# A change to a kernel

A Trainium2 kernel in raw Bass for eight cores. Each change is traced through the code before it is run; then its result is given, and at the end why.

## The inputs

From the reference program:

~~~python
kernel_name = 'mk_seq_postln_d1_jaxref_1024_0453b4'
def setup_inputs(seed: int = 0):
    np.random.seed(seed)
    _w = jnp.asarray
    def _L0_attn_setup():
        import jax, jax.numpy as jnp
        import numpy as np
        D_MODEL = 1024
        N_HEADS = 16
        D_LATENT = 256
        HEAD_DIM = D_MODEL // N_HEADS
        def apply_rope(x):
            B, T, H, D = x.shape
            inv_freq = 1.0 / 10000.0 ** (jnp.arange(0, D, 2, dtype=jnp.float32) / D)
            t = jnp.arange(T, dtype=jnp.float32)
            freqs = t[:, None] * inv_freq[None, :]
            sin_f = jnp.sin(freqs)[None, :, None, :]
            cos_f = jnp.cos(freqs)[None, :, None, :]
            x1, x2 = jnp.split(x, 2, axis=-1)
            return jnp.concatenate([x1 * cos_f - x2 * sin_f, x1 * sin_f + x2 * cos_f], axis=-1)
        key = jax.random.key(seed)
        ks = jax.random.split(key, 10)
        B, T = (4, 4096)
        s = lambda fan_in: 1.0 / np.sqrt(fan_in)
        return {'x': jax.random.normal(ks[0], (B, T, D_MODEL), dtype=jnp.float32), 'Wq': jax.random.normal(ks[1], (D_MODEL, D_MODEL), dtype=jnp.float32) * s(D_MODEL), 'bq': jnp.zeros((D_MODEL,), jnp.float32), 'Wdown': jax.random.normal(ks[2], (D_MODEL, D_LATENT), dtype=jnp.float32) * s(D_MODEL), 'bdown': jnp.zeros((D_LATENT,), jnp.float32), 'Wup': jax.random.normal(ks[3], (D_LATENT, 2 * D_MODEL), dtype=jnp.float32) * s(D_LATENT), 'bup': jnp.zeros((2 * D_MODEL,), jnp.float32), 'Wout': jax.random.normal(ks[4], (D_MODEL, D_MODEL), dtype=jnp.float32) * s(D_MODEL), 'bout': jnp.zeros((D_MODEL,), jnp.float32)}
    _L0_attn_in = _L0_attn_setup()
    def _L0_ffn_setup():
        import jax, jax.numpy as jnp
        import numpy as np
        DIM = 1024
        HIDDEN = 3072
        SCALE = 1.0 / 127.0
        def _dequant(w_int, dtype):
            return w_int.astype(dtype) * jnp.asarray(SCALE, dtype)
        key = jax.random.key(seed)
        k_x, k_g, k_u, k_d = jax.random.split(key, 4)
        x = jax.random.normal(k_x, (4, 2048, DIM), dtype=jnp.float32)
        w_gate = jax.random.randint(k_g, (HIDDEN, DIM), -127, 128, dtype=jnp.int32)
        w_up = jax.random.randint(k_u, (HIDDEN, DIM), -127, 128, dtype=jnp.int32)
        w_down = jax.random.randint(k_d, (DIM, HIDDEN), -127, 128, dtype=jnp.int32)
        return {'x': x, 'w_gate': w_gate, 'w_up': w_up, 'w_down': w_down}
    _L0_ffn_in = _L0_ffn_setup()
    _d = {
        "L0_attn_x": _L0_attn_in["x"],
        "L0_attn_Wq": _L0_attn_in["Wq"],
        "L0_attn_bq": _L0_attn_in["bq"],
        "L0_attn_Wdown": _L0_attn_in["Wdown"],
        "L0_attn_bdown": _L0_attn_in["bdown"],
        "L0_attn_Wup": _L0_attn_in["Wup"],
        "L0_attn_bup": _L0_attn_in["bup"],
        "L0_attn_Wout": _L0_attn_in["Wout"],
        "L0_attn_bout": _L0_attn_in["bout"],
        "L0_ffn_w_gate": _L0_ffn_in["w_gate"],
        "L0_ffn_w_up": _L0_ffn_in["w_up"],
        "L0_ffn_w_down": _L0_ffn_in["w_down"],
    }
    _x0 = _d["L0_attn_x"]
    _d["L0_attn_x"] = jax.random.normal(jax.random.fold_in(jax.random.key(seed), 1), (4, 8192, 1024), dtype=_x0.dtype)
    del _x0
    return _d
~~~

## The kernel

This version passes the check below. Parts that the changes do not touch are left out, as marked.

~~~python
# ... lines 1 to 4 stand in the diff
from concourse.bass_utils import run_bass_kernel_spmd
F32 = mybir.dt.float32
BF16 = mybir.dt.bfloat16
I32 = mybir.dt.int32
U16 = mybir.dt.uint16
AF = mybir.ActivationFunctionType
ALU = mybir.AluOpType
AX = mybir.AxisListType
NCORES = 8
D = 1024
NH = 16
HD = 64
DL = 256
FF = 3072
TPC = 4096
ST = 512
NST = TPC // ST
XC = D // 128
NCH = TPC // 128
MT = FF // 128
EPS = 1e-5
SCL_FF = 1.0 / (127.0 * 127.0)
EXP_SET = "natural_log_exp_and_others"
SILU_SET = "silu_and_others"
HPOS = ([16, 17, 18, 19] + [12, 13] + [20, 21, 22, 23] + [14, 15] + [8, 9, 10, 11] +
        [0, 1, 2, 3] + [4, 5, 6, 7])
HALVES = [
    ([("lat", 0, 0), ("lat", 1, 0)], [("q", 0, 0), ("v", 0, 0), ("v", 0, 1)]),
    ([("q", 1, 0), ("v", 1, 0), ("v", 1, 1)], [("q", 2, 0), ("q", 3, 0)]),
    ([("q", 4, 0), ("k", 0, 0), ("k", 1, 0)],
     [("v", 2, 0), ("q", 5, 0), ("k", 2, 0), ("v", 2, 1), ("k", 3, 0)]),
# ... lines 36 to 58 stand in the diff
    x_d = nc.dram_tensor("x", [TPC, D], F32, kind="ExternalInput")
    wq_d = nc.dram_tensor("wq", [128, 8192], F32, kind="ExternalInput")
    wdl_d = nc.dram_tensor("wdl", [128, 2048], F32, kind="ExternalInput")
    wupk_d = nc.dram_tensor("wupk", [128, 2048], F32, kind="ExternalInput")
    wupv_d = nc.dram_tensor("wupv", [128, 2048], F32, kind="ExternalInput")
    wout_d = nc.dram_tensor("wout", [128, 8192], F32, kind="ExternalInput")
    wg_d = nc.dram_tensor("wg", [128, 24576], I32, kind="ExternalInput")
    wu_d = nc.dram_tensor("wu", [128, 24576], I32, kind="ExternalInput")
    wdn_d = nc.dram_tensor("wdn", [128, 24576], I32, kind="ExternalInput")
    bias_d = nc.dram_tensor("bias", [128, 48], F32, kind="ExternalInput")
    bv_d = nc.dram_tensor("bv", [128, D], F32, kind="ExternalInput")
    bout_d = nc.dram_tensor("bout", [128, D], F32, kind="ExternalInput")
    id_d = nc.dram_tensor("idm", [128, 128], F32, kind="ExternalInput")
    y_d = nc.dram_tensor("y", [TPC, D], F32, kind="ExternalOutput")
    v_s = nc.dram_tensor("v_s", [NCH, 128, D], BF16)
    x1_s = nc.dram_tensor("x1_s", [TPC, D], BF16)
    x1t_s = nc.dram_tensor("x1t_s", [NST, 128, 4 * D], BF16)
    ctx = contextlib.ExitStack()
    E = ctx.enter_context
    with ctx:
# ... lines 79 to 84 left out
        wdl = sb("wdl", U0 + 16384, 2048, BF16)
        wupk = sb("wupk", U0 + 20480, 2048, BF16)
        wupv = sb("wupv", U0 + 24576, 2048, BF16)
        xT = [sb(f"xT{i}", U0 + 28672 + 8192 * i, 4096, BF16) for i in range(2)]
        lat = sb("lat", U0 + 45056, 1024, BF16)
# ... lines 90 to 103 left out
        V = [sb(f"V{i}", O0 + 12288 + 2048 * i, 1024, BF16) for i in range(2)]
        PT = [sb(f"PT{i}", O0 + 16384 + 4096 * i, 2048, BF16) for i in range(2)]
        avn = [sb(f"avn{i}", O0 + 24576 + 2048 * i, 1024, BF16) for i in range(2)]
        x1 = [sb(f"x1_{i}", O0 + 28672 + 2048 * i, 1024, BF16) for i in range(2)]
        x1t = [sb(f"x1t{i}", O0 + 32768 + 2048 * i, 1024, BF16) for i in range(2)]
        bout = sb("bout_sb", O0 + 36864, 1024, F32)
# ... lines 110 to 116 left out
        rc = sb("rc", O0 + 47744, 16, F32)
        rc2 = sb("rc2", O0 + 47808, 32, F32)
        T0 = O0 + 51200
        st6 = [sb(f"st6_{i}", T0 + 64 * i, 12, F32) for i in range(2)]
        mv = [sb(f"mv{i}", T0 + 128 + 32 * i, 2, F32) for i in range(2)]
        rstd = [sb(f"rstd{i}", T0 + 192 + 32 * i, 1, F32) for i in range(2)]
        nmb = [sb(f"nmb{i}", T0 + 256 + 32 * i, 1, F32) for i in range(2)]
        vep = sb("vep", T0 + 320, 1, F32)
        bvt = sb("bvt", T0 + 384, 1024, F32)
        h = sb("h", O0, 12288, BF16)
        x1Tb1 = sb("x1Tb1", O0 + 24576, 4096, BF16)
        x1k = [sb(f"x1k{i}", O0 + 32768 + 2048 * i, 1024, BF16) for i in range(2)]
        r2 = [sb(f"r2_{i}", O0 + 36864 + 4096 * i, 1024, F32) for i in range(3)]
# ... lines 130 to 135 stand in the diff
        PR = [E(nc.psum_tensor(f"PR{i}", [128, 512], F32)) for i in range(3)]
        X = E(nc.psum_tensor("X", [128, 512], F32))
# ... lines 138 to 144 stand in the diff
        d_wg = sem("d_wg")
        d_wu = [sem(f"d_wu{k}") for k in range(8)]
        d_wdn = [sem(f"d_wdn{k}") for k in range(8)]
        d_xp = [sem(f"d_xp{k}") for k in range(4)]
        d_xk = [sem(f"d_xk{i}") for i in range(3)]
        d_vs, d_v = [sem("d_vs0"), sem("d_vs1")], [sem("d_v0"), sem("d_v1")]
        d_x1, d_x1t = [sem("d_x10"), sem("d_x11")], [sem("d_x1t0"), sem("d_x1t1")]
        d_x1T, d_x1k = [sem("d_x1T0"), sem("d_x1T1")], [sem("d_x1k0"), sem("d_x1k1")]
        d_y = [sem(f"d_y{i}") for i in range(3)]
        p_pr, p_s, p_av, p_wo, p_t = (sem("p_pr"), sem("p_s"), sem("p_av"), sem("p_wo"),
                                      sem("p_t"))
        p_g, p_u, p_dn = sem("p_g"), sem("p_u"), sem("p_dn")
        a_pr, a_s, a_ex, a_av, a_t = (sem("a_pr"), sem("a_s"), sem("a_ex"), sem("a_av"),
                                      sem("a_t"))
        a_sil, a_y = sem("a_sil"), sem("a_y")
        v_z, v_odd = sem("v_z"), sem("v_odd")
        v_pr, v_cp, v_mx, v_sum, v_rc, v_pt = (
            sem("v_pr"), sem("v_cp"), sem("v_mx"), sem("v_sum"), sem("v_rc"), sem("v_pt"))
        v_wo, v_bn, v_mv = sem("v_wo"), sem("v_bn"), sem("v_mv")
        v_h, v_r2, v_bn2, v_mv2 = sem("v_h"), sem("v_r2"), sem("v_bn2"), sem("v_mv2")
        g_xb, g_sub, g_p, g_rs, g_st = (sem("g_xb"), sem("g_sub"), sem("g_p"), sem("g_rs"),
# ... lines 166 to 200 stand in the diff
                        pe.wait_ge(d_wq[a], 16)
                        x3 = x[:, :].rearrange("p (c k f t) -> p c f k t", c=8, k=4, f=2)
                        for e in range(2):
                            for c in range(8):
                                o = a * 1024 + c * 128 + e * 64
                                for hf in range(2):
                                    mm = pe.matmul(
                                        PR[n % 3][64 * hf:64 * hf + 64, 256 * e:256 * e + 256],
                                        wq[:, o:o + 64], x3[:, c, hf],
# ... lines 210 to 216 stand in the diff
                                o = a * 256 + c * 128 + e * 64
                                for hf in range(2):
                                    mm = pe.matmul(
                                        PR[n % 3][64 * hf:64 * hf + 64, 256 * e:256 * e + 256],
                                        wupk[:, o:o + 64], l3[:, c, hf],
# ... lines 222 to 237 stand in the diff
                    if c >= 3:
                        pe.wait_ge(a_av, c - 2)
                    if c >= 4:
                        pe.wait_ge(v_wo, 2 * (c - 3))
                    for g in range(8):
                        col = ck * 1024 + g * 128
                        for hf in range(2):
                            o = ((g // 4) * 2 + hf) * 512 + (g % 4) * 128
                            mm = pe.matmul(S[:, o:o + 128],
                                           Q[st % 2][64 * hf:64 * hf + 64, col:col + 128],
                                           K[st % 2][64 * hf:64 * hf + 64, col:col + 128],
                                           start=True, stop=True)
                    mm.then_inc(p_s, 1)
                def weigh_values(c):
                    pe.wait_ge(v_pt, 4 * (c + 1))
                    pe.wait_ge(d_v[c % 2], 16 * (c // 2 + 1))
# ... lines 254 to 258 left out
                    for g in range(8):
                        for hf in range(2):
                            b = ((g // 4) * 2 + hf) * 4 + g % 4
                            n = hf * 8 + g
                            mm = pe.matmul(S[64 * hf:64 * hf + 64, g * 128:(g + 1) * 128],
                                           V[c % 2][:, n * 64:(n + 1) * 64],
                                           PT[c % 2][:, b * 128:(b + 1) * 128],
                                           start=True, stop=True)
                    mm.then_inc(p_av, 1)
                def project_out(c):
# ... lines 269 to 275 left out
                    for hf in range(2):
                        for j in range(8):
                            mm = pe.matmul(S[:, 1024 + hf * 512:1536 + hf * 512],
# ... lines 279 to 281 left out
                        mm.then_inc(p_wo, 1)
                def turn(c):
                    pe.wait_ge(g_x1, c + 1)
                    if c >= 1:
                        pe.wait_ge(a_t, c)
                    if c == 0:
                        pe.wait_ge(d_id, 16)
                    xo = X[:, :].bitcast(BF16)
                    for j in range(8):
                        mm = pe.transpose(xo[:, j * 128:(j + 1) * 128],
                                          x1[c % 2][:, j * 128:(j + 1) * 128], ident[:, :])
                    mm.then_inc(p_t, 1)
                def gate_up(n):
                    st, m = n // MT, n % MT
                    x = x1Tb[st % 2][:, :].rearrange("p (k j t) -> p k j t", k=4, j=8)
                    if m == 0:
# ... lines 298 to 305 stand in the diff
                        mm = pe.matmul(PR[2 * n % 3][:, :],
                                       wg[:, m * 1024 + j * 128:m * 1024 + (j + 1) * 128],
                                       x[:, :, j, :], start=(j == 0), stop=(j == 7))
                    mm.then_inc(p_g, 1)
                    if st == 0 and m % 3 == 0:
                        pe.wait_ge(d_wu[m // 3], 48)
                    if n >= 1:
                        pe.wait_ge(a_sil, n)
                    for j in range(8):
                        mm = pe.matmul(PR[(2 * n + 1) % 3][:, :],
                                       wu[:, m * 1024 + j * 128:m * 1024 + (j + 1) * 128],
                                       x[:, :, j, :], start=(j == 0), stop=(j == 7))
                    mm.then_inc(p_u, 1)
                KORD = list(range(9, MT)) + list(range(9))
                def down(n):
                    t, hf = n // 2 % 4, n % 2
                    if n == 0:
                        pe.wait_ge(a_av, NCH)
                        pe.wait_ge(v_wo, 2 * NCH)
                    if n >= 4:
                        pe.wait_ge(v_r2, n - 3)
                    for j, k in enumerate(KORD):
                        if n == 0 and k % 3 == 0:
                            pe.wait_ge(d_wdn[k // 3], 48)
                        if n % 8 == 0:
                            pe.wait_ge(v_h, MT * (n // 8) + max(KORD[:j + 1]) + 1)
                        o = HPOS[k] * 512 + t * 128
                        mm = pe.matmul(DB[n % 4], h[:, o:o + 128],
# ... lines 334 to 343 stand in the diff
                        weigh_values(i - 2)
                    if i >= 3:
                        project_out(i - 3)
                    for u in then:
                        project(*u)
                    if i >= 4:
                        turn(i - 4)
                weigh_values(NCH - 2)
                project_out(NCH - 3)
                gate_up(0)
                turn(NCH - 4)
                weigh_values(NCH - 1)
# ... lines 356 to 364 left out
                for st in range(NST):
# ... lines 366 to 370 left out
            def _(act):
                def evict(n, st, kind, a, b):
                    src = PR[n % 3]
                    act.wait_ge(p_pr, n + 1)
                    if kind == "lat":
                        act.activation(lat[:, a * 512:(a + 1) * 512], src[:, :], AF.Identity,
                                       bias=bdl[:, a:a + 1]).then_inc(a_pr, 1)
                    else:
                        dst, bs = (Q, bq) if kind == "q" else (K, bk)
# ... lines 380 to 385 left out
                        op.then_inc(a_pr, 1)
# ... lines 387 to 400 left out
                def collect(c):
                    act.wait_ge(p_av, c + 1)
# ... lines 403 to 416 left out
                    act.activation(x1t[c % 2][:, :], X[:, :].bitcast(BF16),
                                   AF.Copy).then_inc(a_t, 1)
                def finish_tile(n):
                    act.wait_ge(g_st2, n + 1)
                    act.activation(r2[n % 3][:, :], r2[n % 3][:, :], AF.Identity,
                                   bias=nmb[n % 2][:, :], scale=rstd[n % 2][:, :]
                                   ).then_inc(a_y, 1)
                def silu(n):
                    act.wait_ge(p_g, n + 1)
                    if n >= 2:
                        act.wait_ge(v_h, n - 1)
                    act.activation(sil[n % 2][:, :], PR[2 * n % 3][:, :], AF.Silu,
# ... lines 429 to 440 stand in the diff
                    if i >= 5:
                        turned(i - 5)
# ... lines 443 to 449 stand in the diff
                collect(NCH - 2)
                silu(0)
                turned(NCH - 4)
                collect(NCH - 1)
                silu(1)
                turned(NCH - 3)
                silu(2)
                turned(NCH - 2)
                silu(3)
                silu(4)
                turned(NCH - 1)
                for st in range(NST):
                    for m in range(5 if st == 0 else 0, MT):
                        silu(MT * st + m)
                    for n in range(max(4 * st - 1, 0), 4 * st + 3):
                        finish_tile(n)
                finish_tile(4 * NST - 1)
            @blk.vector
            def _(ve):
                def evict(n, st, kind, a, b):
# ... lines 470 to 478 stand in the diff
                    dst, bs = (Q, bq) if kind == "q" else (K, bk)
                    o = dst[st % 2][:, :].rearrange("p (n g t) -> p g n t", g=16, t=2)
                    b2 = bs[:, 2 * a:2 * a + 2].unsqueeze(2).unsqueeze(3)
                    ve.tensor_tensor(o[:, 2 * a:2 * a + 2],
                                     PR[n % 3][:, :].rearrange("p (g n t) -> p g n t", g=2, t=2),
                                     b2.broadcast_to([128, 2, 128, 2]), ALU.add).then_inc(v_pr, 1)
                def pick_odd(c, b):
                    i_ = S[32 * b:32 * b + 32, :].rearrange("p (n b g t) -> p n b g t",
                                                            b=4, g=16, t=2)
                    o = Sc[c % 2][32 * b:32 * b + 32, :].rearrange("p (n g) -> p n g", g=16)
                    k = odd[32 * b:32 * b + 32, :].rearrange("p (n g) -> p n g", g=16)
                    ve.wait_ge(a_s, 4 * c + b + 1)
# ... lines 491 to 506 left out
                def turn(c, b):
                    if b == 0:
                        ve.wait_ge(g_p, c + 1)
                        if c >= 2:
                            ve.wait_ge(p_av, c - 1)
# ... lines 512 to 528 left out
                    for hf in range(2):
                        ve.wait_ge(v_wo, 2 * c + hf + 1)
                        ve.bn_stats(st6[0][:, 6 * hf:6 * hf + 6],
                                    x[:, hf * 512:(hf + 1) * 512]).then_inc(v_bn, 1)
                def scale_of(c):
                    ve.wait_ge(v_bn, 2 * (c + 1))
                    if c >= 2:
                        ve.wait_ge(g_st, c - 1)
                    ve.bn_aggr(mv[c % 2][:, :], st6[0][:, :].rearrange("p (a b) -> p a b", b=6)
                               ).then_inc(v_mv, 1)
                ve.memset(PT[0][:, :], 0.0).then_inc(v_z, 1)
                ve.memset(PT[1][:, :], 0.0).then_inc(v_z, 1)
                ve.wait_ge(d_c, 16)
# ... lines 542 to 551 stand in the diff
                        pick_odd(i, 0)
                    if i >= 1:
                        inverse(i - 1)
                    if i >= 0:
                        for b in range(1, 4):
                            pick_odd(i, b)
                    for u in early[:1]:
                        evict(*u)
                    if i >= 0:
                        largest(i)
                    for u in early[1:]:
                        evict(*u)
                    if i >= 1:
# ... lines 565 to 574 left out
                    if i % 4 == 1:
# ... lines 576 to 578 left out
                        for u in late:
                            evict(*u)
                    else:
                        for u in late[:1]:
# ... lines 583 to 585 left out
                        for u in late[1:2]:
# ... lines 587 to 589 left out
                        for u in late[2:]:
                            evict(*u)
                def hidden(n):
# ... lines 593 to 595 left out
                    if n == 0:
                        ve.wait_ge(p_av, NCH - 1)
                    elif n == 6:
                        ve.wait_ge(p_av, NCH)
                    elif n == 12:
                        ve.wait_ge(g_x1, NCH - 2)
                    elif n == 16:
                        ve.wait_ge(g_x1, NCH - 1)
                    elif n == 20:
# ... lines 605 to 608 left out
                    ve.tensor_tensor(h[:, o:o + 512], PR[(2 * n + 1) % 3][:, :], sil[n % 2][:, :],
# ... lines 610 to 618 left out
                hidden(0)
                for hf in range(2):
                    residual(NCH - 2, hf)
                spread(NCH - 2)
                scale_of(NCH - 2)
                hidden(1)
                for hf in range(2):
                    residual(NCH - 1, hf)
                spread(NCH - 1)
                scale_of(NCH - 1)
                for st in range(NST):
                    for m in range(2 if st == 0 else 0, MT):
                        hidden(MT * st + m)
                    if st == 0:
                        ve.wait_ge(g_xb, NCH)
                        ve.wait_ge(a_ex, NCH)
                        ve.wait_ge(d_vs[1], 128 * (NCH // 2))
                    for t in range(4):
                        n = 4 * st + t
                        r = r2[n % 3]
                        ve.wait_ge(d_x1k[n % 2], 16 * (n // 2 + 1))
                        if n >= 3:
                            ve.wait_ge(d_y[n % 3], 16 * (n // 3))
                        for hf in range(2):
                            ve.wait_ge(p_dn, 2 * n + hf + 1)
                            ve.scalar_tensor_tensor(
                                r[:, hf * 512:(hf + 1) * 512], DB[(2 * n + hf) % 4], SCL_FF,
                                x1k[n % 2][:, hf * 512:(hf + 1) * 512], ALU.mult,
                                ALU.add).then_inc(v_r2, 1)
                            ve.wait_ge(v_r2, 2 * n + hf + 1)
                            if n >= 1 and hf == 0:
                                ve.wait_ge(v_mv2, n)
                            ve.bn_stats(st6[1][:, 6 * hf:6 * hf + 6],
                                        r[:, hf * 512:(hf + 1) * 512]).then_inc(v_bn2, 1)
                        ve.wait_ge(v_bn2, 2 * (n + 1))
                        if n >= 2:
                            ve.wait_ge(g_st2, n - 1)
                        ve.bn_aggr(mv[n % 2][:, :], st6[1][:, :].rearrange("p (a b) -> p a b", b=6)
                                   ).then_inc(v_mv2, 1)
# ... lines 658 to 672 stand in the diff
                            sp.wait_ge(g_x1, c - 2)
                        sp.dma_start(xk[c % 3][:, :], x_d[c * 128:(c + 1) * 128, :]
                                     ).then_inc(d_xk[c % 3], 16)
                    if 0 <= i - 4 < NCH:
                        c = i - 4
                        sp.wait_ge(g_x1, c + 1)
                        sp.dma_start(x1_s[c * 128:(c + 1) * 128, :], x1[c % 2][:, :]
                                     ).then_inc(d_x1[c % 2], 16)
                    if 0 <= i - 5 < NCH:
                        c = i - 5
# ... lines 683 to 699 stand in the diff
                        sp.dma_start(x1Tb0[:, :], x1t_s[0, :, :]).then_inc(d_x1T[0], 16)
                def residual_in(n):
                    if n >= 2:
                        sp.wait_ge(v_r2, 2 * (n - 1))
                    sp.dma_start(x1k[n % 2][:, :], x1_s[n * 128:(n + 1) * 128, :]
                                 ).then_inc(d_x1k[n % 2], 16)
                def tile_out(n):
                    sp.wait_ge(a_y, n + 1)
                    sp.dma_start(y_d[n * 128:(n + 1) * 128, :], r2[n % 3][:, :]
                                 ).then_inc(d_y[n % 3], 16)
                for b in range(2):
                    sp.wait_ge(d_x1[b], 16 * (NCH // 2))
                    sp.wait_ge(d_x1t[b], 16 * (NCH // 2))
                sp.wait_ge(p_t, NCH)
                for st in range(NST):
                    if st + 1 < NST:
                        if st:
                            sp.wait_ge(p_u, MT * st)
                        sp.dma_start(x1Tb[(st + 1) % 2][:, :], x1t_s[st + 1, :, :]
                                     ).then_inc(d_x1T[(st + 1) % 2], 16)
                    residual_in(4 * st)
                    residual_in(4 * st + 1)
                    if st:
                        tile_out(4 * st - 1)
                    for t in range(3):
                        if t < 2:
                            residual_in(4 * st + t + 2)
                        tile_out(4 * st + t)
                tile_out(4 * NST - 1)
                for b in range(3):
                    sp.wait_ge(d_y[b], 16 * ((4 * NST - b + 2) // 3))
            @blk.gpsimd
# ... lines 732 to 758 stand in the diff
                gp.wait_ge(d_bo, 16)
                def add_bias(c):
                    gp.wait_ge(d_xk[c % 3], 16 * (c // 3 + 1))
                    gp.tensor_tensor(xk[c % 3][:, :], xk[c % 3][:, :], bout[:, :],
                                     ALU.add).then_inc(g_xb, 1)
                def probs(c):
                    e4 = Eb[:, :].rearrange("p (n g) -> p n g", g=16).unsqueeze(3)
                    r4 = rc2[:, :].rearrange("p (n e) -> p n e", e=2).unsqueeze(2)
                    gp.wait_ge(v_rc, c + 1)
                    gp.tensor_tensor(rc2[:, :].rearrange("p (n e) -> p n e", e=2),
                                     rc[:, :].unsqueeze(2).broadcast_to([128, 16, 2]),
                                     par.unsqueeze(1).broadcast_to([128, 16, 2]),
                                     ALU.mult).then_inc(g_r2, 1)
# ... lines 772 to 782 left out
                                     Sc[c % 2][:, :].rearrange("p (n g) -> p n g", g=16),
                                     mx[:, :].unsqueeze(2).broadcast_to([128, 16, 16]),
                                     ALU.subtract).then_inc(g_sub, 1)
                def scale_of(c):
                    m = mv[c % 2]
                    gp.wait_ge(v_mv, c + 1)
                    if c >= 2:
                        gp.wait_ge(g_x1, c - 1)
                    gp.tensor_tensor(vep[:, :], m[:, 1:2], eps, ALU.add).then_inc(g_ve, 1)
                    gp.wait_ge(g_ve, c + 1)
                    gp.tensor_tensor(rstd[c % 2][:, :], vep[:, :], mhalf, ALU.pow).then_inc(g_rs, 1)
                    gp.wait_ge(g_rs, c + 1)
                    gp.tensor_scalar(nmb[c % 2][:, :], m[:, 0:1], rstd[c % 2][:, :], -1.0, ALU.mult,
# ... lines 796 to 801 stand in the diff
                    gp.tensor_scalar(x1[c % 2][:, :], xk[c % 3][:, :], rstd[c % 2][:, :],
                                     nmb[c % 2][:, :], ALU.mult, ALU.add).then_inc(g_x1, 1)
                for i in range(NCH):
                    if i % 4 == 0 and i // 4 + 2 < NST:
                        load_x(i // 4 + 2)
                    if i >= 1:
                        probs(i - 1)
                    if i >= 4:
                        scale_of(i - 4)
                        normalise(i - 4)
                    subtract(i)
                    if i >= 2:
                        add_bias(i - 2)
                    if 2 <= i < 26:
                        m = i - 2
# ... lines 817 to 823 stand in the diff
                probs(NCH - 1)
                scale_of(NCH - 4)
                normalise(NCH - 4)
                add_bias(NCH - 2)
                load_up(4)
                add_bias(NCH - 1)
                load_up(5)
                scale_of(NCH - 3)
                normalise(NCH - 3)
                for k in range(6, 8):
                    load_up(k)
                gp.wait_ge(p_s, NCH)
                def load_down(k):
# ... lines 837 to 850 left out
                for n in range(4 * NST):
# ... lines 852 to 871 left out
def kernel(L0_attn_x, L0_attn_Wq, L0_attn_bq, L0_attn_Wdown, L0_attn_bdown,
# ... lines 873 to 899 left out
    common = dict(
        wq=_lhsT_pieces(Wq), wdl=_lhsT_pieces(Wd), wupk=_lhsT_pieces(Wuk),
        wupv=_rows(Wuv), wout=_rows(Wo),
# ... lines 903 to 906 left out
        bout=np.ascontiguousarray(np.broadcast_to(bo, (128, D))),
# ... lines 908 to 910 left out
    for i in range(NCORES):
# ... lines 912 to 914 left out
        m["xt"] = np.ascontiguousarray(
            xc.reshape(NST, ST, XC, 128).transpose(0, 3, 2, 1).reshape(NST, 128, XC * ST))
        in_maps.append(m)
    nc = build_nc()
    res = run_bass_kernel_spmd(nc, in_maps, core_ids=list(range(NCORES)))
# ... lines 920 to 923 left out
~~~

## The check

Each version is built for the chip and then run in the instruction-level simulator with its race detector on. The run must end, and the outputs must be finite and agree with the reference within bounds. A version can fail by a data race, a semaphore race, a deadlock, NaN or inf, wrong values, a read of memory that it has not written, or a refusal by the build. The simulator fills memory that was never written with NaN and refuses most reads of bytes that still belong to an earlier tile.

## Change 1, to the kernel above

~~~diff
--- before.py
+++ after.py
@@ -1,4 +1,5 @@
 import contextlib
+import itertools
 import numpy as np
 import concourse.bass as bass
 import concourse.mybir as mybir
@@ -36,23 +37,48 @@
     ([("q", 6, 0), ("k", 4, 0), ("k", 5, 0)],
      [("k", 6, 0), ("q", 7, 0), ("k", 7, 0), ("v", 3, 0), ("v", 3, 1)]),
 ]
-QTR = [first + then for first, then in HALVES]
-USES = [u for quarter in QTR for u in quarter]
-NU = len(USES)
-QBASE = [sum(len(x) for x in QTR[:k]) for k in range(4)]
-def on_act(kind, a):
-    return kind == "lat" or (kind == "q" and a != 3) or (kind == "k" and a not in (3, 6))
-def on_dve(kind, a):
-    return not on_act(kind, a)
-ABEF = [sum(on_act(u[0], u[1]) for u in USES[:n]) for n in range(NU + 1)]
-VBEF = [sum(on_dve(u[0], u[1]) for u in USES[:n]) for n in range(NU + 1)]
-def a_through(n):
-    return (n // NU) * ABEF[NU] + ABEF[n % NU + 1]
-def v_through(n):
-    return (n // NU) * VBEF[NU] + VBEF[n % NU + 1]
-LAST_Q = max(n for n, u in enumerate(USES) if u[0] in "qk")
+HEADS = ([("lat", 0, 0), ("lat", 1, 0)] + [("k", a, 0) for a in range(8)] +
+         [("q", a, 0) for a in range(8)])
+VALUES = [("v", a, b) for a in range(4) for b in range(2)]
+def slots():
+    plan, n = {}, 0
+    for i in range(-1, NCH):
+        st = i // 4 + 1
+        first, then = [], []
+        if i == -1:
+            first = [(0,) + u for u in HEADS]
+        elif i == 0:
+            first = [(0,) + u for u in VALUES] + [(1,) + u for u in HALVES[0][0]]
+            then = [(1, "q", 0, 0)]
+        elif i == 1:
+            first = [(1, "q", 1, 0)] + [(1, "v", a, b) for a in range(2) for b in range(2)]
+            then = [(1,) + u for u in HALVES[1][1]]
+        elif st < NST:
+            first = [(st,) + u for u in HALVES[i % 4][0]]
+            then = [(st,) + u for u in HALVES[i % 4][1]]
+        k = len(first)
+        numbered = [(n + j,) + u for j, u in enumerate(first + then)]
+        plan[i] = numbered[:k], numbered[k:]
+        n += len(numbered)
+    return plan
+PLAN = slots()
+USES = [u for i in range(-1, NCH) for u in PLAN[i][0] + PLAN[i][1]]
+NUSE = len(USES)
+def on_act(st, kind, a):
+    if kind == "lat":
+        return True
+    if st == 0:
+        return kind != "v" and a % 2 == 0
+    return (kind == "q" and a != 3) or (kind == "k" and a not in (3, 6))
+def on_dve(st, kind, a):
+    return not on_act(st, kind, a)
+ATHRU = list(itertools.accumulate(int(on_act(*u[1:4])) for u in USES))
+VTHRU = list(itertools.accumulate(int(on_dve(*u[1:4])) for u in USES))
+XLAST = [max(u[0] for u in USES if u[1] == st and u[2] in ("lat", "q")) for st in range(NST)]
+LATENT = [max(u[0] for u in USES if u[1] == st and u[2] == "lat") for st in range(NST)]
+QKLAST = [max(u[0] for u in USES if u[1] == st and u[2] in ("q", "k")) for st in range(NST)]
 def use_no(st, kind, a, b=0):
-    return st * NU + USES.index((kind, a, b))
+    return next(u[0] for u in USES if u[1:] == (st, kind, a, b))
 def build_nc():
     nc = bass.Bass("TRN2", target_bir_lowering=False)
     xt_d = nc.dram_tensor("xt", [NST, 128, XC * ST], F32, kind="ExternalInput")
@@ -130,6 +156,8 @@
         sil = [sb(f"sil{i}", O0 + 49152 + 1024 * i, 512, BF16) for i in range(2)]
         x1Tb = [x1Tb0, x1Tb1]
         vtok = [vtok0, vtok1]
+        def values_of(c):
+            return x1[c - 2] if c in (2, 3) else vtok[c % 2]
         bq, bk, bdl = bias[:, 0:16], bias[:, 16:32], bias[:, 32:34]
         par, eps, mhalf = bias[:, 34:36], bias[:, 36:37], bias[:, 37:38]
         S = E(nc.psum_tensor("S", [128, 2048], F32))
@@ -138,7 +166,8 @@
         DB = [S[:, 512 * k:512 * (k + 1)] for k in range(4)]
         def sem(name):
             return E(nc.semaphore(name))
-        d_c, d_xT, d_wdl = sem("d_c"), [sem("d_xT0"), sem("d_xT1")], sem("d_wdl")
+        d_c, d_xT = sem("d_c"), [sem("d_xT0"), sem("d_xT1")]
+        d_wdl = [sem(f"d_wdl{k}") for k in range(2)]
         d_wq = [sem(f"d_wq{m}") for m in range(8)]
         d_wk, d_wv, d_wo, d_bv, d_bo, d_id = (sem("d_wk"), sem("d_wv"), sem("d_wo"), sem("d_bv"),
                                               sem("d_bo"), sem("d_id"))
@@ -166,35 +195,21 @@
                                         sem("g_st"))
         g_x1, g_r2 = sem("g_x1"), sem("g_r2")
         g_ve, g_ve2, g_rs2, g_st2 = sem("g_ve"), sem("g_ve2"), sem("g_rs2"), sem("g_st2")
-        def quarter_of(i):
-            st = i // 4 + 1
-            if st >= NST:
-                return st, 0, []
-            return st, st * NU + QBASE[i % 4], QTR[i % 4]
-        def halves_of(i):
-            st, n0, uses = quarter_of(i)
-            numbered = [(n0 + j, st) + u for j, u in enumerate(uses)]
-            k = len(HALVES[i % 4][0])
-            return numbered[:k], numbered[k:]
         with nc.Block() as blk:
             @blk.tensor
             def _(pe):
                 def project(n, st, kind, a, b):
                     out = PR[n % 3][:, :]
                     if n >= 3:
-                        if a_through(n - 3):
-                            pe.wait_ge(a_pr, a_through(n - 3))
-                        if v_through(n - 3):
-                            pe.wait_ge(v_pr, v_through(n - 3))
+                        if ATHRU[n - 3]:
+                            pe.wait_ge(a_pr, ATHRU[n - 3])
+                        if VTHRU[n - 3]:
+                            pe.wait_ge(v_pr, VTHRU[n - 3])
                     x = xT[st % 2]
                     if kind == "lat":
                         if a == 0:
-                            if st:
-                                pe.wait_ge(d_xT[st % 2], 16 * ((st + 1) // 2))
-                            pe.wait_ge(d_wdl, 16)
+                            pe.wait_ge(d_xT[st % 2], 16 * ((st + 1) // 2))
                         for c in range(8):
-                            if st == 0 and a == 0 and c % 2 == 0:
-                                pe.wait_ge(d_xp[c // 2], 16)
                             mm = pe.matmul(out, wdl[:, a * 1024 + c * 128:a * 1024 + (c + 1) * 128],
                                            x[:, c * 512:(c + 1) * 512], start=(c == 0), stop=(c == 7))
                     elif kind == "q":
@@ -210,7 +225,7 @@
                                         start=(c == 0), stop=(c == 7))
                     elif kind == "k":
                         pe.wait_ge(d_wk, 16)
-                        pe.wait_ge(a_pr, a_through(use_no(st, "lat", 1)))
+                        pe.wait_ge(a_pr, ATHRU[LATENT[st]])
                         l3 = lat[:, :].rearrange("p (c k f t) -> p c f k t", c=2, k=4, f=2)
                         for e in range(2):
                             for c in range(2):
@@ -222,16 +237,29 @@
                                         start=(c == 0), stop=(c == 1))
                     else:
                         pe.wait_ge(d_wv, 16)
-                        pe.wait_ge(a_pr, a_through(use_no(st, "lat", 1)))
+                        pe.wait_ge(a_pr, ATHRU[LATENT[st]])
                         for c in range(2):
                             mm = pe.matmul(out, lat[:, c * 512 + a * 128:c * 512 + (a + 1) * 128],
                                            wupv[:, c * 1024 + b * 512:c * 1024 + (b + 1) * 512],
                                            start=(c == 0), stop=(c == 1))
                     mm.then_inc(p_pr, 1)
+                def first_latent():
+                    for c in range(8):
+                        if c % 2 == 0:
+                            pe.wait_ge(d_xp[c // 2], 16)
+                        for a in range(2):
+                            if c == 0:
+                                pe.wait_ge(d_wdl[a], 16)
+                            mm = pe.matmul(PR[a][:, :],
+                                           wdl[:, a * 1024 + c * 128:a * 1024 + (c + 1) * 128],
+                                           xT[0][:, c * 512:(c + 1) * 512],
+                                           start=(c == 0), stop=(c == 7))
+                            if c == 7:
+                                mm.then_inc(p_pr, 1)
                 def scores(c):
                     st, ck = c // 4, c % 4
-                    pe.wait_ge(a_pr, a_through(NU * st + LAST_Q))
-                    pe.wait_ge(v_pr, v_through(NU * st + LAST_Q))
+                    pe.wait_ge(a_pr, ATHRU[QKLAST[st]])
+                    pe.wait_ge(v_pr, VTHRU[QKLAST[st]])
                     if c >= 1:
                         pe.wait_ge(a_s, 4 * c)
                         pe.wait_ge(v_cp, 4 * c)
@@ -298,8 +326,8 @@
                         pe.wait_ge(d_x1T[st % 2], 16 * (st // 2 + 1))
                     if n == 0:
                         pe.wait_ge(d_wg, 16 * MT)
-                        pe.wait_ge(a_pr, a_through(NU * NST - 1))
-                        pe.wait_ge(v_pr, v_through(NU * NST - 1))
+                        pe.wait_ge(a_pr, ATHRU[NUSE - 1])
+                        pe.wait_ge(v_pr, VTHRU[NUSE - 1])
                     if n >= 2:
                         pe.wait_ge(v_h, n - 1)
                     for j in range(8):
@@ -334,10 +362,13 @@
                                        wdn[:, k * 1024 + hf * 512:k * 1024 + (hf + 1) * 512],
                                        start=(j == 0), stop=(j == MT - 1))
                     mm.then_inc(p_dn, 1)
-                for i in range(-4, NCH):
+                for i in range(-1, NCH):
                     if i >= 0:
                         scores(i)
-                    first, then = halves_of(i)
+                    first, then = PLAN[i]
+                    if i < 0:
+                        first_latent()
+                        first = first[2:]
                     for u in first:
                         project(*u)
                     if i >= 2:
@@ -429,12 +460,12 @@
                                    scale=1.0 / 127.0).then_inc(a_sil, 1)
                 act.preload_act_table_set(EXP_SET)
                 act.wait_ge(d_c, 16)
-                for i in range(-4, NCH):
-                    first, then = halves_of(i)
+                for i in range(-1, NCH):
+                    first, then = PLAN[i]
                     if i >= 0:
                         pick_even(i)
                     for u in first:
-                        if on_act(u[2], u[3]):
+                        if on_act(*u[1:4]):
                             evict(*u)
                     if i >= 2:
                         collect(i - 2)
@@ -443,7 +474,7 @@
                     if i >= 0:
                         exps(i)
                     for u in then:
-                        if on_act(u[2], u[3]):
+                        if on_act(*u[1:4]):
                             evict(*u)
                 act.preload_act_table_set(SILU_SET)
                 turned(NCH - 5)
@@ -470,9 +501,9 @@
                     ve.wait_ge(p_pr, n + 1)
                     if kind == "v":
                         c = 4 * st + a
-                        if c >= 2 and b == 0:
+                        if c >= 4 and b == 0:
                             ve.wait_ge(d_vs[c % 2], 128 * (c // 2))
-                        ve.tensor_tensor(vtok[c % 2][:, b * 512:(b + 1) * 512], PR[n % 3][:, :],
+                        ve.tensor_tensor(values_of(c)[:, b * 512:(b + 1) * 512], PR[n % 3][:, :],
                                          bvt[:, b * 512:(b + 1) * 512], ALU.add
                                          ).then_inc(v_pr, 1)
                         return
@@ -542,10 +573,10 @@
                 ve.tensor_copy(odd[:, :], par[:, 1:2].broadcast_to([128, 256])).then_inc(v_odd, 1)
                 ve.wait_ge(d_bv, 16)
                 ve.wait_ge(v_odd, 1)
-                for i in range(-4, NCH):
-                    first, then = halves_of(i)
-                    early = [u for u in first if on_dve(u[2], u[3])]
-                    late = [u for u in then if on_dve(u[2], u[3])]
+                for i in range(-1, NCH):
+                    first, then = PLAN[i]
+                    early = [u for u in first if on_dve(*u[1:4])]
+                    late = [u for u in then if on_dve(*u[1:4])]
                     if i >= 1:
                         total(i - 1)
                     if i >= 0:
@@ -658,15 +689,29 @@
             @blk.sync
             def _(sp):
                 sp.dma_start(bias[:, :], bias_d[:, :]).then_inc(d_c, 16)
+                def values_out(i):
+                    for n, st, kind, a, b in (PLAN[i][0] + PLAN[i][1] if i < NCH else []):
+                        if kind == "v" and b == 1:
+                            c = 4 * st + a
+                            sp.wait_ge(v_pr, VTHRU[n])
+                            rows = v_s[c, :, :].rearrange("(b g t) (n d) -> b t n g d",
+                                                          b=4, t=2, d=64)
+                            for b in range(4):
+                                for t in range(2):
+                                    sp.dma_start(rows[b, t], values_of(c)[2 * b + t:128:8, :].rearrange(
+                                        "p (g d) -> p g d", d=64)).then_inc(d_vs[c % 2], 16)
+                def values_in(c):
+                    sp.wait_ge(d_vs[c % 2], 128 * (c // 2 + 1))
+                    if c >= 2:
+                        sp.wait_ge(p_av, c - 1)
+                    sp.dma_start(V[c % 2][:, :], v_s[c, :, :]).then_inc(d_v[c % 2], 16)
+                sp.wait_ge(d_xp[3], 16)
                 sp.dma_start(bvt[:, :], bv_d[:, :]).then_inc(d_bv, 16)
-                for i in range(-4, NCH + 5):
-                    if i == 0:
-                        sp.dma_start(bout[:, :], bout_d[:, :]).then_inc(d_bo, 16)
-                    if 0 <= i < NCH:
-                        sp.wait_ge(d_vs[i % 2], 128 * (i // 2 + 1))
-                        if i >= 2:
-                            sp.wait_ge(p_av, i - 1)
-                        sp.dma_start(V[i % 2][:, :], v_s[i, :, :]).then_inc(d_v[i % 2], 16)
+                sp.dma_start(bout[:, :], bout_d[:, :]).then_inc(d_bo, 16)
+                values_out(0)
+                for i in range(NCH + 5):
+                    if i < NCH:
+                        values_in(i)
                     if 0 <= i - 1 < NCH:
                         c = i - 1
                         if c >= 3:
@@ -683,17 +728,8 @@
                         sp.wait_ge(a_t, c + 1)
                         sp.dma_start(x1t_s[c // 4, :, (c % 4) * 1024:(c % 4 + 1) * 1024],
                                      x1t[c % 2][:, :]).then_inc(d_x1t[c % 2], 16)
-                    st, n0, uses = quarter_of(i)
-                    for j, (kind, a, b) in enumerate(uses):
-                        if kind == "v" and b == 1:
-                            c = 4 * st + a
-                            sp.wait_ge(v_pr, v_through(n0 + j))
-                            rows = v_s[c, :, :].rearrange("(b g t) (n d) -> b t n g d",
-                                                          b=4, t=2, d=64)
-                            for b in range(4):
-                                for t in range(2):
-                                    sp.dma_start(rows[b, t], vtok[c % 2][2 * b + t:128:8, :].rearrange(
-                                        "p (g d) -> p g d", d=64)).then_inc(d_vs[c % 2], 16)
+                    if i:
+                        values_out(i)
                     if i == 12:
                         for b in range(2):
                             sp.wait_ge(d_x1t[b], 32)
@@ -732,27 +768,26 @@
             def _(gp):
                 def load_x(st):
                     if st >= 2:
-                        gp.wait_ge(p_pr, NU * (st - 1))
+                        gp.wait_ge(p_pr, XLAST[st - 2] + 1)
                     gp.dma_start(xT[st % 2][:, :], xt_d[st, :, :]).then_inc(d_xT[st % 2], 16)
                 def load_up(k):
                     for m in range(3 * k, 3 * k + 3):
                         gp.dma_start(wu[:, m * 1024:(m + 1) * 1024],
                                      wu_d[:, m * 1024:(m + 1) * 1024]).then_inc(d_wu[k], 16)
-                gp.dma_start(wdl[:, :], wdl_d[:, :]).then_inc(d_wdl, 16)
-                for k in range(4):
+                gp.dma_start(wdl[:, 0:1024], wdl_d[:, 0:1024]).then_inc(d_wdl[0], 16)
+                gp.dma_start(xT[0][:, 0:1024], xt_d[0, :, 0:1024]).then_inc(d_xp[0], 16)
+                gp.dma_start(wdl[:, 1024:2048], wdl_d[:, 1024:2048]).then_inc(d_wdl[1], 16)
+                for k in range(1, 4):
                     gp.dma_start(xT[0][:, k * 1024:(k + 1) * 1024],
                                  xt_d[0, :, k * 1024:(k + 1) * 1024]).then_inc(d_xp[k], 16)
+                gp.dma_start(wupk[:, :], wupk_d[:, :]).then_inc(d_wk, 16)
                 for m in range(8):
                     gp.dma_start(wq[:, m * 1024:(m + 1) * 1024], wq_d[:, m * 1024:(m + 1) * 1024]
                                  ).then_inc(d_wq[m], 16)
-                    if m == 1:
-                        gp.dma_start(wupk[:, :], wupk_d[:, :]).then_inc(d_wk, 16)
-                    if m == 3:
-                        gp.dma_start(wupv[:, :], wupv_d[:, :]).then_inc(d_wv, 16)
+                gp.dma_start(wupv[:, :], wupv_d[:, :]).then_inc(d_wv, 16)
+                load_x(1)
                 gp.dma_start(ident[:, :], id_d[:, :]).then_inc(d_id, 16)
-                gp.wait_ge(p_pr, QBASE[2])
-                load_x(1)
-                gp.wait_ge(d_vs[1], 256)
+                gp.wait_ge(d_vs[1], 128)
                 for k in range(2):
                     gp.dma_start(wout[:, k * 4096:(k + 1) * 4096],
                                  wout_d[:, k * 4096:(k + 1) * 4096]).then_inc(d_wo, 16)
@@ -796,6 +831,8 @@
                                      ALU.mult).then_inc(g_st, 1)
                 def normalise(c):
                     gp.wait_ge(g_st, c + 1)
+                    if c < 2:
+                        gp.wait_ge(d_vs[c], 256)
                     if c >= 2:
                         gp.wait_ge(p_t, c - 1)
                         gp.wait_ge(d_x1[c % 2], 16 * (c // 2))
@@ -817,7 +854,7 @@
                         gp.dma_start(wg[:, m * 1024:(m + 1) * 1024],
                                      wg_d[:, m * 1024:(m + 1) * 1024]).then_inc(d_wg, 16)
                     if i == NCH - 4:
-                        gp.wait_ge(p_pr, NU * NST)
+                        gp.wait_ge(p_pr, NUSE)
                         gp.wait_ge(d_vs[0], 128 * (NCH // 2))
                     if i >= NCH - 4:
                         load_up(i - NCH + 4)
~~~

### Trace

1. The hunks in order:
- The import of `itertools`.
- Scheduling tables: `PLAN`, `USES`, `ATHRU`, `VTHRU`, `XLAST`, `LATENT` and `QKLAST` replace the quarter arithmetic. Supertile 0 gets its own layout.
- `values_of(c)`: chunks 2 and 3 go to `x1[0]` and `x1[1]`, the others to `vtok[c % 2]`.
- `d_wdl` becomes two semaphores.
- Tensor queue: `project` waits, the new `first_latent` on PR[0] and PR[1], `scores` and `gate_up` counts, and the loop from -1.
- Scalar queue: the loop and the `on_act` arguments.
- Vector queue: the `d_vs` wait now applies at `c >= 4`; the destination is `values_of(c)`.
- Sync queue: `values_out`, `values_in`, a wait on `d_xp[3]`, and `bout` moved earlier.
- GpSimd queue: load order, `XLAST`, `d_vs[1]` at 128 instead of 256, a `d_vs[c]` wait at 256 in `normalise`, and `NUSE`.

2. Table numbering. At i=-1 there are 18 uses: lat n=0,1; k n=2..9; q n=10..17. At i=0 `first` holds eight v uses, n=18..25, and lat of supertile 1, n=26,27; `then` holds q 0, n=28. At i=1: q 1 is 29, v is 30..33, and q 2 and q 3 are 34,35. Tuples are (n, st, kind, a, b), so `on_act(*u[1:4])` receives st, kind, a. The shapes agree with `project(n, st, kind, a, b)`.

3. Does `first_latent` damage a bank or a count? Group a=0 is in PR[0] and a=1 in PR[1], which are separate full banks, so the two open accumulation groups do not clear each other's bits. Both increment `p_pr` at c=7, a=0 before a=1, matching n=0 and n=1. Each `wdl` half has its own wait, `pe.wait_ge(d_wdl[a], 16)`, and each `xT[0]` piece has `d_xp[c // 2]`. The reads are covered, and `first[2:]` drops exactly the two latent uses.

4. Could the latents of supertile 1 overwrite `lat` while the values of supertile 0 read it? Evictions n=26,27 wait `p_pr` at 27 and 28, which come after the eight v matmuls n=18..25. That is ordered. `k` and `v` wait `ATHRU[LATENT[st]]`, an inclusive prefix at the second lat use.

5. `xT`: `load_x(2)` waits `XLAST[0] + 1` = 18, and the last lat or q use of supertile 0 is n=17. It then fills `xT[0]`, and supertile 2 waits `d_xT[0]` at 16*(3//2)=16. Supertile 1 waits `d_xT[1]` at 16. Both match one load each.

6. Start-up progress. GpSimd issues all four `d_xp` loads before it waits on anything, so `sp.wait_ge(d_xp[3], 16)` is met. Then `bvt` is loaded, and the vector queue passes `d_bv`. At i=-1 it evicts the odd k and q uses and the scalar queue the even ones. At i=0 `scores(0)` needs exactly those. The vector queue does `pick_odd(0, ...)`, then the early evictions, so chunks 0 to 3 reach `v_pr`. GpSimd blocks on `d_vs[1]` at 128, which needs sync transfers that need only `v_pr`. No cycle appears in the printed lines; the body of `largest` is left out.

7. Now the values. The old guard was `if c >= 2 and b == 0: ve.wait_ge(d_vs[c % 2], 128 * (c // 2))`. For c=2 it made the eviction, and hence chunk 2's output transfers, follow the full landing of chunk 0. The new guard starts at c=4. Buffer safety remains: chunk 2 writes `x1[0]` and chunk 3 `x1[1]`, and `normalise(0)` and `normalise(1)` wait `d_vs[c]` at 256 before overwriting them. Chunk 4 waits `d_vs[0]` at 256, the sum of chunks 0 and 2, so `vtok[0]` is free.

8. Does the semaphore count still identify a chunk? `values_out(0)` runs over all uses of `PLAN[0]`. The uses with kind v and b=1 are n=19, 21, 23, 25, i.e. chunks 0, 1, 2, 3. For each it waits only `v_pr` at `VTHRU[n]` and issues eight transfers of +16. Chunk 0 adds 128 to `d_vs[0]`, chunk 2 another 128 to the same `d_vs[0]`; chunks 1 and 3 do likewise on `d_vs[1]`. No line in that loop waits on `d_vs`.

9. Then comes `values_in(0)`: `sp.wait_ge(d_vs[0], 128 * (c // 2 + 1))`, which is 128, followed by `sp.dma_start(V[0][:, :], v_s[0, :, :])`. At that wait sixteen transfers, 256 increments, may be in flight. The value 128 can be made of seven transfers from chunk 0 and one from chunk 2. The Trainium skill, in its DMA page, says completion is not FIFO per issuing engine and that two in-flight transfers sharing a semaphore let a wait pass before the earlier one has landed. Issue order on the sync queue therefore closes nothing.

10. Does another line order chunk 0 before chunk 2 is issued? Chunk 2's eviction n=22 waits `p_pr` at 23, and the matmul n=22 waits `VTHRU[19]`: these order evictions, not DMA landings. `v_pr` says only that the source is written. The vector queue's next `d_vs` wait is at chunk 4, after all of these. GpSimd's `normalise` waits come later still. Nothing closes the question.

11. The same holds for `values_in(1)` at i=1: `d_vs[1]` at 128 with chunks 1 and 3 both outstanding. GpSimd's `gp.wait_ge(d_vs[1], 128)` is likewise met by a mix; previously 256 was used there with one chunk in flight per semaphore. At i=2, `values_in(2)` waits 256, and chunk 4 cannot have been issued before 256 was reached, so from there on the counts are exact.

12. Consequence in memory: `v_s[0]` may be read while a chunk 0 transfer is still writing it, an unordered DRAM access that stems from the ambiguous wait. The race lies in the semaphore itself, since the count does not tell which increments met it.

13. Remaining places. `bout` is loaded before `d_bo` is waited on. `gate_up` uses `NUSE - 1`, the last index, and `load_up` uses `NUSE`, the count. Both agree with the tables.

14. Weighing: banks, latents, `xT` and buffer reuse hold in the printed lines. The fault is the `d_vs` wait at 128 with two chunks' increments outstanding, first for chunks 0 and 2, and likewise chunks 1 and 3. The forecast is a semaphore race; a data race report on `v_s` is the next likeliest form.

Verdict before the run: it fails with a semaphore race (chance of passing: 8 in 100).

### Result

The version failed with a semaphore race.

~~~text
SemaphoreRace: SP (I-15170) increments semaphore 144:d_vs1 from 128 to 144 and is not ordered after Pool (I-15883)'s wait for it >= 128, which can be met by SP (I-15152) (incremented it to 16), SP (I-15153) (incremented it to 32), SP (I-15154) (incremented it to 48), SP (I-15155) (incremented it to 64), SP (I-15156) (incremented it to 80), SP (I-15157) (incremented it to 96), SP (I-15158) (incremented it to 112), SP (I-15159) (incremented it to 128) and also by SP (I-15153) (incremented it to 32), SP (I-15154) (incremented it to 48), SP (I-15155) (incremented it to 64), SP (I-15156) (incremented it to 80), SP (I-15157) (incremented it to 96), SP (I-15158) (incremented it to 112), SP (I-15159) (incremented it to 128) and this update: on hardware the wait may pass after either.
~~~

## Trying a fix

Step 11 found this: I-15883 is Pool's `gp.wait_ge(d_vs[1], 128)`, I-15152 to I-15159 are chunk 1's transfers, and I-15170 is chunk 3's first. While these waits take the partial total 128, each chunk must land before the next shares its semaphore; a wait in `values_out` also mends step 9's `d_vs[0]`.

~~~diff
--- before.py
+++ after.py
@@ -695,4 +695,6 @@
                             c = 4 * st + a
                             sp.wait_ge(v_pr, VTHRU[n])
+                            if c >= 2:
+                                sp.wait_ge(d_vs[c % 2], 128 * (c // 2))
                             rows = v_s[c, :, :].rearrange("(b g t) (n d) -> b t n g d",
                                                           b=4, t=2, d=64)
~~~

Chunk 3 is now issued after `d_vs[1]` reached 128, so its increments follow those that Pool counted; chunk 2 does the same on `d_vs[0]`, which makes `values_in(0)` exact. The awaited transfers are all issued earlier by sync, so the wait adds no cycle. From chunk 4 on it repeats the vector queue's threshold. The remaining risk is a second fault in `x1` reuse or in left-out waits, hidden so far. Chance of passing: 88 in 100.

The patched version passed the check.

The pass confirms that the new waits in `values_out` remove the reported race; the patched version was not run on a chip. The patch cures the fault: chunks 2 and 3 are issued only after chunks 0 and 1 have landed. It gives up the overlap of those transfers, while the early evictions into `x1` stay. From chunk 4 on the wait repeats an order that the vector queue already gives. No printed line shows another place to mend.

## Why change 1 failed

The deciding rule is that an increment which a wait for at least a count did not count is safe when it is ordered after that wait, or after the increments that the wait counted. Here it was ordered after neither. The Trainium skill's DMA page gives the reason on hardware: two DMAs in flight on one semaphore can fill each other's count.

Before the change, `if c >= 2 and b == 0:` held the eviction of chunks 2 and 3 until the chunk before on the same semaphore had landed. Raising it to `c >= 4` removed that.

On a chip. A chip can be harmed: `values_in(0)` has the same fault on `d_vs[0]` and may load `v_s[0]` before chunk 0 has landed (not run on a chip).

The trace in hindsight. The forecast was right. Steps 8 to 11 decided it, and step 11 names the very Pool wait reported. Step 14 puts chunks 0 and 2 first; the report names the other pair, on `d_vs1`, but the fault on `d_vs[0]` is in the code all the same. The recounted use numbers (n=18 to 35), the 128 and 256 totals and the `XLAST[0] + 1` = 18 hold. Step 6 left the body of `largest` open; the patched version ran to its end, so no deadlock was hidden there. The feared data race on `v_s` was not reported, and the patched version removes its source too.

To carry over. When a change drops or delays the wait that kept one chunk's DMAs in flight per semaphore, recount every wait on that semaphore: a partial total such as 128 must be reachable only by the increments it stands for.
